# A change to a kernel

A Trainium2 kernel in Tile for eight cores. Each change is traced through the code before it is run; then its result is given, and at the end why.

## The inputs

From the reference program:

~~~python
kernel_name = 'mk_xattn_ffn_d2_seqx_r4_87c2b9'
~~~

The reference program's inputs, by name, type and shape, before any split over the cores:

~~~text
x: bfloat16 [16, 128, 256]
ctx_1024: bfloat16 [16, 128, 256]
L0_xattn_w_q: bfloat16 [256, 256]
L0_xattn_w_k: bfloat16 [256, 256]
L0_xattn_w_v: bfloat16 [256, 256]
L0_ffn_w12: bfloat16 [8, 1024, 256]
L0_ffn_w3: bfloat16 [8, 256, 512]
L0_ffn_gate_w: bfloat16 [8, 256]
L1_xattn_Wk: bfloat16 [16, 16]
L1_xattn_Wq: bfloat16 [16, 16]
L1_xattn_Wv: bfloat16 [16, 16]
L1_ffn_clip_x: bfloat16 [1]
L1_ffn_clip_down: bfloat16 [1]
L1_ffn_w_gate: bfloat16 [704, 256]
L1_ffn_w_up: bfloat16 [704, 256]
L1_ffn_w_down: bfloat16 [256, 704]
~~~

## The kernel

This version passes the check below.

~~~python
import numpy as np
import ml_dtypes
from contextlib import ExitStack
from concourse import mybir
BF = mybir.dt.bfloat16
F32 = mybir.dt.float32
F16 = mybir.dt.float16
AF = mybir.ActivationFunctionType
OP = mybir.AluOpType
AX = mybir.AxisListType
ET = mybir.EngineType
GROUP = [list(range(8))]
ALL = ("core_a", "core_b", "hbm")
MAGIC = 1536.0
NT = [128] * 5 + [64]
C = 128
def input_shard_spec():
    return {
        "x": (ALL, None, None),
        "ctx_1024": (ALL, None, None),
        "L0_ffn_w12": (ALL, None, None),
        "L0_ffn_w3": (ALL, None, None),
        "L1_ffn_w_gate": (ALL, None),
        "L1_ffn_w_up": (ALL, None),
        "L1_ffn_w_down": (ALL, None),
    }
def kernel(tc, ins, outs):
    nc = tc.nc
    V, A, P, G, S = nc.vector, nc.scalar, nc.tensor, nc.gpsimd, nc.sync
    bf = ml_dtypes.bfloat16
    eye = np.eye(128, dtype=np.float32)
    neg = np.triu(np.full((128, 128), -1e30, np.float32), 1)
    bd = np.kron(np.eye(8, dtype=np.float32), np.ones((16, 16), np.float32))
    i16 = np.zeros((128, 128), np.float32)
    i16[:16] = np.tile(np.eye(16, dtype=np.float32), (1, 8))
    iota = np.tile(np.arange(1, 129, dtype=np.float32), (128, 1))
    triu = np.triu(np.ones((128, 128), np.float32))
    rows = np.arange(128)
    hm = np.zeros((128, 8), np.float32)
    for h in range(4):
        hm[:, h] = (rows // 32 == h) & (rows % 32 < 16)
        hm[:, 4 + h] = (rows // 32 == h) & (rows % 32 == 16)
    ca_d = nc.inline_tensor(np.concatenate([eye, neg], axis=1).astype(bf))
    cb_d = nc.inline_tensor(np.concatenate([i16, iota, triu, bd], axis=1).astype(bf))
    cf_d = nc.inline_tensor(hm)
    with ExitStack() as es:
        sb = es.enter_context(tc.sbuf_pool(name="sb", bufs=1))
        wkp = es.enter_context(tc.sbuf_pool(name="wkp", bufs=3))
        ps = es.enter_context(tc.psum_pool(name="ps", bufs=4))
        psy = es.enter_context(tc.psum_pool(name="psy", bufs=1))
        es.enter_context(tc.manual_schedule(engines={ET.PE, ET.Activation, ET.DVE, ET.Pool, ET.SP}))
        def t_(shape, dt, name):
            return sb.tile(shape, dt, name=name)
        def pst(shape, dt=F32):
            return ps.tile(shape, dt, name="mm", tag="mm")
        def yt(i, shape, dt=F32):
            return psy.tile(shape, dt, name=f"y{i}", tag=f"y{i}")
        A.preload_act_table_set("natural_log_exp_and_others")
        xs = t_([128, 2, 256], BF, "xs")
        cx = t_([128, 2, 256], BF, "cx")
        CA = t_([128, 256], BF, "CA")
        CB = t_([128, 512], BF, "CB")
        CF = t_([128, 8], F32, "CF")
        S.dma_start(out=xs[:], in_=ins["x"].rearrange("b s d -> s b d"))
        A.dma_start(out=cx[:], in_=ins["ctx_1024"].rearrange("b s d -> s b d"))
        S.dma_start(out=CA[:], in_=ca_d[:])
        w12 = t_([128, 8, 256], BF, "w12")
        w3 = t_([128, 2, 512], BF, "w3")
        wv_ = ins["L0_ffn_w12"][0].rearrange("(k c p) d -> p c k d", p=128, k=2)
        w12v = w12[:].rearrange("p (c k) d -> p c k d", k=2)
        wq = t_([128, 2, 256], BF, "wq")
        wk = t_([128, 2, 256], BF, "wk")
        wvx = t_([128, 2, 272], BF, "wvx")
        def ld(eng, w, n):
            eng.dma_start(out=w, in_=ins[n].rearrange("(a p) h -> p a h", p=128))
        ld(S, wq[:], "L0_xattn_w_q")
        ld(S, wk[:], "L0_xattn_w_k")
        gw = t_([8, 256], BF, "gw")
        S.dma_start(out=gw[:], in_=ins["L0_ffn_gate_w"][:])
        S.dma_start(out=w12v[:, 0], in_=wv_[:, 0])
        S.dma_start(out=w3[:], in_=ins["L0_ffn_w3"][0].rearrange("(a p) h -> p a h", p=128))
        ld(S, wvx[:, :, 0:256], "L0_xattn_w_v")
        S.dma_start(out=w12v[:, 1], in_=wv_[:, 1])
        wS = t_([16, 3, 16], BF, "wS")
        for i, n in enumerate(("L1_xattn_Wk", "L1_xattn_Wq", "L1_xattn_Wv")):
            S.dma_start(out=wS[:, i, :], in_=ins[n][:])
        S.dma_start(out=CB[:], in_=cb_d[:])
        for c in range(2, 4):
            S.dma_start(out=w12v[:, c], in_=wv_[:, c])
        S.dma_start(out=CF[:], in_=cf_d[:])
        clip = t_([128, 2], BF, "clip")
        for i, n in enumerate(("L1_ffn_clip_x", "L1_ffn_clip_down")):
            S.dma_start(out=clip[:, i:i + 1], in_=ins[n][:].unsqueeze(0).to_broadcast([128, 1]))
        wgu = t_([88, 2, 256], BF, "wgu")
        for i, n in enumerate(("L1_ffn_w_gate", "L1_ffn_w_up")):
            S.dma_start(out=wgu[:, i, :], in_=ins[n][:])
        wdn = t_([32, 704], BF, "wdn")
        S.dma_start(out=wdn[:], in_=ins["L1_ffn_w_down"][:])
        identb, negm = CA[:, 0:128], CA[:, 128:256]
        i16f, iot, triu_b, bdm = [CB[:, i * 128:(i + 1) * 128] for i in range(4)]
        i16r = i16f[0:16]
        hmk = CF[:, 0:4]
        hom = CF[:, 4:8]
        eps = t_([128, 1], F32, "eps")
        G.memset(eps[:], 1e-5)
        ones_b = t_([128, 128], BF, "ones_b")
        G.memset(ones_b[:], 1.0)
        avg_b = t_([128, 128], BF, "avg_b")
        G.memset(avg_b[:], 1.0 / 256.0)
        BDk = t_([128, 8, 32], BF, "BDk")
        G.memset(BDk[:], 0.0)
        V1 = t_([128, 2, 16, 17], BF, "V1")
        G.memset(V1[:, :, :, 16:17], 1.0)
        hm_ = t_([128, 6], F32, "hm_")
        G.memset(hm_[:], 0.0)
        mg = t_([128, 1], F32, "mg")
        G.memset(mg[:], MAGIC)
        qsh = t_([128, 544], BF, "qsh")
        G.memset(qsh[:, 512:544], 0.0)
        xn3p = t_([128, 2, 16, 32], BF, "xn3p")
        G.memset(xn3p[:], 0.0)
        wrep = t_([16, 3, 8, 16], BF, "wrep")
        iox = t_([128, C, 8], BF, "iox")
        identf = t_([128, 128], F32, "identf")
        onesf = t_([128, 128], F32, "onesf")
        hh = t_([128, 6, 256], F32, "hh")
        sgs = t_([128, 6, 256], F32, "sgs")
        ups = t_([128, 2, 256], F32, "ups")
        cm = t_([128, 128], F16, "cm")
        def ln_stats(src, nm):
            st = t_([128, 2, 6], F32, nm + "st")
            mv = t_([128, 2, 2], F32, nm + "mv")
            lv = t_([128, 2], F32, nm + "lv")
            rs = t_([128, 2], F32, nm + "rs")
            def one(b):
                V.bn_stats(out=st[:, b, :], in_=src[:, b, :])
                V.bn_aggr(out=mv[:, b, :], in_=st[:, b, :])
                A.activation(lv[:, b:b + 1], mv[:, b, 1:2], AF.Ln, bias=eps[:])
                A.activation(rs[:, b:b + 1], lv[:, b:b + 1], AF.Exp, scale=-0.5)
            return mv, rs, one
        def ln_norm(src, dst, mv, rs, b, view=lambda a: a):
            V.tensor_scalar(dst, view(src[:, b, :]), mv[:, b, 0:1], rs[:, b:b + 1],
                            op0=OP.subtract, op1=OP.mult)
        def tr4(src, p, ident):
            for b in range(2):
                for a in range(2):
                    P.transpose(p[:, a, b * 128:(b + 1) * 128], src[:, b, a * 128:(a + 1) * 128], ident)
        wch = t_([128, 4, 768], BF, "wch")
        def wprep(c, ev1, ev2):
            pa = yt(c % 2, [128, 2, 2, 128], BF)
            for a in range(2):
                for k in range(2):
                    P.transpose(pa[:, a, k, :], w12v[:, c, k, a * 128:(a + 1) * 128], identb)
            pb = yt(2, [128, 2, 128], BF)
            for k in range(2):
                P.transpose(pb[:, k, :], w3[:, k, c * 128:(c + 1) * 128], identb)
            ev1(wch[:, c, 0:512], pa[:].rearrange("p a k h -> p (a k h)"))
            ev2(wch[:, c, 512:768], pb[:].rearrange("p k h -> p (k h)"))
        vcp = lambda o, i: V.tensor_copy(o, i)
        acp = lambda o, i: A.copy(o, i)
        def warm(n, bank):
            p = yt(bank, [128, 512])
            for _ in range(n):
                P.matmul(p[:], lhsT=ones_b[:], rhs=xs[:].rearrange("p a b -> p (a b)"), start=True, stop=True)
        def hilo(hi, lo, f):
            V.tensor_copy(hi, f)
            V.tensor_tensor(lo, f, hi, op=OP.subtract)
        W = [t_([128, 8, 768], BF, f"W{c}") for c in range(4)]
        QW = t_([128, 8, 544], BF, "QW")
        coll = tc.collective(replica_groups=GROUP, shared_outs=[w[:] for w in W] + [QW[:]], sems=5)
        cc = coll.__enter__()
        def share(c):
            cc.remote_dma_broadcast_einops(W[c][:], wch[:, c, :], remote_sem=cc.sems[c], repeat="R p f -> S p R f")
        xsT = t_([128, 2, 256], BF, "xsT")
        cxT = t_([128, 2, 256], BF, "cxT")
        kT = t_([128, 2, 256], BF, "kT")
        qT = t_([128, 2, 256], BF, "qT")
        v = t_([128, 2, 256], BF, "v")
        px = pst([128, 2, 256], BF)
        tr4(xs, px, identb)
        pc = pst([128, 2, 256], BF)
        tr4(cx, pc, identb)
        mv, rs, st1 = ln_stats(xs, "l1")
        st1(0)
        st1(1)
        V.tensor_copy(xsT[:], px[:])
        A.copy(cxT[:], pc[:])
        pw = pst([128, 256])
        for a in range(2):
            P.matmul(pw[:], lhsT=avg_b[:], rhs=wq[:, a, :], start=a == 0, stop=a == 1)
        wqc = t_([128, 2, 256], BF, "wqc")
        V.tensor_tensor(wqc[:], wq[:], pw[:].unsqueeze(1).to_broadcast([128, 2, 256]), op=OP.subtract)
        rs16 = t_([128, 2], F32, "rs16")
        V.tensor_scalar(rs16[:], rs[:], 1.0 / 16.0, None, op0=OP.mult)
        pk = pst([128, 2, 256])
        for m in range(2):
            for a in range(2):
                P.matmul(pk[:, m, :], lhsT=wk[:, a, m * 128:(m + 1) * 128], rhs=cxT[:, a, :],
                         start=a == 0, stop=a == 1)
        A.copy(kT[:], pk[:])
        gT = t_([128, 2, 8], BF, "gT")
        pgt = yt(3, [128, 2, 8], BF)
        for a in range(2):
            P.transpose(pgt[:, a, :], gw[:, a * 128:(a + 1) * 128], identb[0:8, 0:8])
        V.tensor_copy(gT[:], pgt[:])
        pq = pst([128, 2, 256])
        for m in range(2):
            for a in range(2):
                P.matmul(pq[:, m, :], lhsT=wqc[:, a, m * 128:(m + 1) * 128], rhs=xsT[:, a, :],
                         start=a == 0, stop=a == 1)
        V.tensor_copy(qT[:], pq[:])
        pgm = yt(3, [128, 8])
        for a in range(2):
            P.matmul(pgm[:], lhsT=avg_b[:], rhs=gT[:, a, :], start=a == 0, stop=a == 1)
        gcf = t_([128, 2, 8], F32, "gcf")
        ghl = t_([128, 2, 16], BF, "ghl")
        V.tensor_tensor(gcf[:], gT[:], pgm[:].unsqueeze(1).to_broadcast([128, 2, 8]), op=OP.subtract)
        hilo(ghl[:, :, 0:8], ghl[:, :, 8:16], gcf[:])
        wprep(0, acp, acp)
        share(0)
        sc = pst([128, 2, 128])
        for b in range(2):
            bs = slice(b * 128, (b + 1) * 128)
            P.matmul(sc[:, b, :], lhsT=identb, rhs=negm, start=True, stop=False)
            for a in range(2):
                P.matmul(sc[:, b, :], lhsT=qT[:, a, bs], rhs=kT[:, a, bs], start=False, stop=a == 1)
        nmx = t_([128, 2], F32, "nmx")
        nmr = t_([128, 2], F32, "nmr")
        V.tensor_reduce(out=nmx[:], in_=sc[:], axis=AX.X, op=OP.max, negate=True)
        V.tensor_tensor(nmr[:], nmx[:], rs16[:], op=OP.mult)
        pr = t_([128, 2, 128], BF, "pr")
        ssum = t_([128, 2], F32, "ssum")
        for b in range(2):
            A.activation(pr[:, b, :], sc[:, b, :], AF.Exp, scale=rs16[:, b:b + 1], bias=nmr[:, b:b + 1],
                         accum_out=ssum[:, b:b + 1])
        wvT = t_([128, 2, 256], BF, "wvT")
        pwt = pst([128, 2, 256], BF)
        for dc in range(2):
            for a in range(2):
                P.transpose(pwt[:, a, dc * 128:(dc + 1) * 128], wvx[:, dc, a * 128:(a + 1) * 128], identb)
        V.tensor_copy(wvT[:], pwt[:])
        pgx = yt(3, [128, 2, 8])
        for b in range(2):
            for i, (hl, a) in enumerate(((0, 0), (0, 1), (1, 0), (1, 1))):
                P.matmul(pgx[:, b, :], lhsT=xsT[:, a, b * 128:(b + 1) * 128], rhs=ghl[:, a, hl * 8:hl * 8 + 8],
                         start=i == 0, stop=i == 3)
        xsg = t_([128, 2, 8], F32, "xsg")
        V.tensor_copy(xsg[:], pgx[:])
        wprep(1, acp, acp)
        share(1)
        pwg = yt(3, [128, 2, 16])
        for dc in range(2):
            for a in range(2):
                P.matmul(pwg[:, dc, :], lhsT=wvT[:, a, dc * 128:(dc + 1) * 128], rhs=ghl[:, a, :],
                         start=a == 0, stop=a == 1)
        wgh = t_([128, 2, 16], F32, "wgh")
        wgf = t_([128, 2, 8], F32, "wgf")
        V.tensor_copy(wgh[:], pwg[:])
        V.tensor_tensor(wgf[:], wgh[:, :, 0:8], wgh[:, :, 8:16], op=OP.add)
        hilo(wvx[:, :, 256:264], wvx[:, :, 264:272], wgf[:])
        rsum = t_([128, 2], F32, "rsum")
        V.reciprocal(rsum[:], ssum[:])
        pT = t_([128, 2, 128], BF, "pT")
        pp = pst([128, 2, 128], BF)
        for b in range(2):
            P.transpose(pp[:, b, :], pr[:, b, :], identb)
        V.tensor_copy(pT[:], pp[:])
        vgh = t_([128, 2, 16], F32, "vgh")
        vgf = t_([128, 2, 8], F32, "vgf")
        vg = t_([128, 2, 16], BF, "vg")
        pvs = [pst([128, 272]) for _ in range(2)]
        for b in range(2):
            for a in range(2):
                P.matmul(pvs[b][:], lhsT=cxT[:, a, b * 128:(b + 1) * 128], rhs=wvx[:, a, :],
                         start=a == 0, stop=a == 1)
        for b in range(2):
            V.tensor_copy(vgh[:, b, :], pvs[b][:, 256:272])
        V.tensor_tensor(vgf[:], vgh[:, :, 0:8], vgh[:, :, 8:16], op=OP.add)
        hilo(vg[:, :, 0:8], vg[:, :, 8:16], vgf[:])
        for b in range(2):
            A.copy(v[:, b, :], pvs[b][:, 0:256])
        pga = yt(3, [128, 2, 8])
        for b in range(2):
            for i in range(2):
                P.matmul(pga[:, b, :], lhsT=pT[:, b, :], rhs=vg[:, b, i * 8:i * 8 + 8], start=i == 0, stop=i == 1)
        po = pst([128, 2, 256])
        for b in range(2):
            P.matmul(po[:, b, :], lhsT=pT[:, b, :], rhs=v[:, b, :], start=True, stop=True)
        wprep(2, acp, acp)
        share(2)
        wprep(3, acp, acp)
        share(3)
        x1 = t_([128, 2, 256], F32, "x1")
        gsb = t_([128, 2, 8], F32, "gsb")
        m8 = t_([128, 2, 8], F32, "m8")
        sel = t_([128, 2, 8], BF, "sel")
        for b in range(2):
            V.scalar_tensor_tensor(gsb[:, b, :], pga[:, b, :], rsum[:, b:b + 1], xsg[:, b, :], op0=OP.mult, op1=OP.add)
        for b in range(2):
            V.max(out=m8[:, b, :], in_=gsb[:, b, :])
        V.tensor_tensor(sel[:], gsb[:], m8[:, :, 1:2].to_broadcast([128, 2, 8]), op=OP.is_ge)
        for b in range(2):
            V.scalar_tensor_tensor(x1[:, b, :], po[:, b, :], rsum[:, b:b + 1], xs[:, b, :],
                                   op0=OP.mult, op1=OP.add)
        rk = yt(3, [128, 2, 8])
        P.matmul(rk[:, 0, :], lhsT=triu_b, rhs=sel[:, 0, :], start=True, stop=True)
        P.matmul(rk[:, 1, :], lhsT=triu_b, rhs=sel[:, 1, :], start=True, stop=False)
        P.matmul(rk[:, 1, :], lhsT=ones_b[:], rhs=sel[:, 0, :], start=False, stop=True)
        slot = t_([128, 2, 8], BF, "slot")
        V.tensor_tensor(slot[:], rk[:], sel[:], op=OP.mult)
        G.tensor_copy(wrep[:], wS[:].unsqueeze(2).to_broadcast([16, 3, 8, 16]))
        G.tensor_copy(iox[:], iot.unsqueeze(2).to_broadcast([128, C, 8]))
        G.tensor_copy(identf[:], identb)
        G.memset(onesf[:], 1.0)
        G.memset(hh[:, 5, :], 0.0)
        G.memset(cm[:], -MAGIC)
        mv, rs, st1 = ln_stats(x1, "l2")
        st1(0)
        st1(1)
        mrs = t_([128, 2], F32, "mrs")
        V.scalar_tensor_tensor(mrs[:], mv[:, :, 0], -1.0, rs[:], op0=OP.mult, op1=OP.mult)
        xn2 = t_([128, 2, 256], BF, "xn2")
        for b in range(2):
            A.activation(xn2[:, b, :], x1[:, b, :], AF.Identity, scale=rs[:, b:b + 1], bias=mrs[:, b:b + 1])
        A.preload_act_table_set("silu_and_others")
        Pm = t_([128, 2, C, 8], BF, "Pm")
        for b in range(2):
            V.tensor_tensor(Pm[:, b], iox[:], slot[:, b, :].unsqueeze(1).to_broadcast([128, C, 8]), op=OP.is_equal)
        BDv = t_([128, 128], BF, "BDv")
        KTp = t_([128, 4, 256], BF, "KTp")
        KM = t_([128, 4, 2, 4, 128], BF, "KM")
        def prep_bd():
            p = pst([128, 2, 128])
            r2 = lambda i: wrep[:, i].rearrange("p a b -> p (a b)")
            P.matmul(p[:, 0, :], lhsT=r2(0), rhs=r2(1), start=True, stop=True)
            P.matmul(p[:, 1, :], lhsT=r2(2), rhs=i16r, start=True, stop=True)
            V.scalar_tensor_tensor(BDk[:, :, 0:16], p[:, 0, :].rearrange("p (h d) -> p h d", d=16), 0.25,
                                   bdm.rearrange("p (h d) -> p h d", d=16), op0=OP.mult, op1=OP.mult)
            V.tensor_tensor(BDv[:], p[:, 1, :], bdm, op=OP.mult)
        def prep_kt(a):
            p = pst([128, 2, 256])
            for s in range(2):
                P.matmul(p[:, s, :], lhsT=BDk[:, 4 * s:4 * s + 4, :].rearrange("p a b -> p (a b)"), rhs=cxT[:, a, :],
                         start=True, stop=True)
            A.copy(KTp[:, 2 * a:2 * a + 2, :], p[:])
        def prep_km():
            for j in range(4):
                for h in range(4):
                    G.tensor_scalar(KM[:, j, :, h, :], KTp[:, j, :].rearrange("p (b k) -> p b k", b=2),
                                    hmk[:, h:h + 1], hom[:, h:h + 1], op0=OP.mult, op1=OP.add)
        def prep_v():
            p = pst([128, 2, 256])
            for b in range(2):
                for a in range(2):
                    P.matmul(p[:, b, a * 128:(a + 1) * 128], lhsT=cxT[:, a, b * 128:(b + 1) * 128], rhs=BDv[:],
                             start=True, stop=True)
            A.copy(V1[:, :, :, 0:16], p[:].rearrange("p b (h d) -> p b h d", d=16))
        prep_bd()
        prep_kt(0)
        prep_kt(1)
        prep_v()
        xg = t_([128, 2, 8, C], BF, "xg")
        def dispatch(g, a):
            p = pst([128, 4, C])
            for b in range(2):
                P.matmul(p[:], lhsT=xn2[:, b, a * 128:(a + 1) * 128],
                         rhs=Pm[:, b, :, g * 4:g * 4 + 4].rearrange("p c e -> p e c"), start=b == 0, stop=b == 1)
            (acp if a == 0 else vcp)(xg[:, a, g * 4:g * 4 + 4, :], p[:])
        for g in range(2):
            for a in range(2):
                dispatch(g, a)
        prep_km()
        z = t_([128, 2], F32, "z")
        th = t_([128, 2], F32, "th")
        p2 = t_([128, 2], F32, "p2")
        wa = t_([128, 2, 8], F32, "wa")
        wg = t_([128, 2, 8], BF, "wg")
        def gates1():
            V.tensor_tensor(z[:], m8[:, :, 0], m8[:, :, 1], op=OP.subtract)
            V.tensor_tensor(z[:], z[:], rs[:], op=OP.mult)
            A.activation(th[:], z[:], AF.Tanh, scale=0.5)
        def gates2():
            V.tensor_scalar(p2[:], th[:], -0.5, 0.5, op0=OP.mult, op1=OP.add)
            for b in range(2):
                V.tensor_scalar(wa[:, b, :], gsb[:, b, :], m8[:, b, 0:1], th[:, b:b + 1], op0=OP.is_ge, op1=OP.mult)
                V.tensor_scalar(wa[:, b, :], wa[:, b, :], p2[:, b:b + 1], None, op0=OP.add)
            V.tensor_tensor(wg[:], sel[:], wa[:], op=OP.mult)
        PmT = t_([128, 2, 8, 128], BF, "PmT")
        Pw = t_([128, 2, C, 8], BF, "Pw")
        def weigh(b):
            V.tensor_tensor(Pw[:, b], Pm[:, b], wg[:, b, :].unsqueeze(1).to_broadcast([128, C, 8]), op=OP.mult)
        def pmt(b, g):
            p = pst([128, 4, 128], BF)
            for e in range(4):
                P.transpose(p[:, e, :], Pw[:, b, :, g * 4 + e], identb)
            A.copy(PmT[:, b, g * 4:g * 4 + 4], p[:])
        flag = t_([1, 1], mybir.dt.int32, "flag")
        cmx = t_([1, 1], F32, "cmx")
        nmx4 = t_([4, 2], F32, "nmx4")
        nm1 = t_([1, 1], F32, "nm1")
        f1 = t_([1, 1], F32, "f1")
        sq = t_([128, 4, 256], BF, "sq")
        selb = t_([128, 4], BF, "selb")
        def bound1():
            V.tensor_copy(selb[:], hmk)
            V.tensor_tensor(sq[:], KTp[:], KTp[:], op=OP.mult)
        def bound2(i):
            p = pst([4, 512])
            P.matmul(p[:], lhsT=selb[:], rhs=sq[:, 2 * i:2 * i + 2, :], start=True, stop=True)
            V.tensor_reduce(out=nmx4[:, i:i + 1], in_=p[:], axis=AX.X, op=OP.max)
        def bound3():
            p = pst([1, 2, 8])
            for i in range(2):
                P.matmul(p[:, 0, 4 * i:4 * i + 4], lhsT=nmx4[:, i:i + 1], rhs=identf[0:4, 0:4], start=True, stop=True)
            for b in range(2):
                P.matmul(p[:, 1, :], lhsT=ones_b[:, 0:1], rhs=sel[:, b, :], start=b == 0, stop=b == 1)
            V.tensor_reduce(out=nm1[:], in_=p[:, 0, :], axis=AX.X, op=OP.max)
            V.tensor_reduce(out=cmx[:], in_=p[:, 1, :], axis=AX.X, op=OP.max)
            V.tensor_scalar(f1[:], cmx[:], C + 0.5, None, op0=OP.is_gt)
            V.scalar_tensor_tensor(flag[:], nm1[:], 24.0, f1[:], op0=OP.is_gt, op1=OP.add)
        qam = t_([88, 2], F32, "qam")
        qsc = t_([88, 2], F32, "qsc")
        qiv = t_([88, 2], F32, "qiv")
        qu = t_([88, 2, 256], F16, "qu")
        qq = t_([88, 2, 256], BF, "qq")
        dam = t_([32, 2], F32, "dam")
        dsc = t_([32, 1], F32, "dsc")
        div = t_([32, 1], F32, "div")
        du = t_([32, 704], F16, "du")
        dq = t_([32, 704], BF, "dq")
        def q_amax(i):
            V.tensor_reduce(out=qam[:, i:i + 1], in_=wgu[:, i, :], axis=AX.X, op=OP.max, apply_absolute_value=True)
        def d_amax(i):
            V.tensor_reduce(out=dam[:, i:i + 1], in_=wdn[:, i * 352:(i + 1) * 352], axis=AX.X, op=OP.max,
                            apply_absolute_value=True)
        def q_scale():
            V.tensor_scalar(qsc[:], qam[:], 1.0 / 127.0, None, op0=OP.mult)
            V.reciprocal(qiv[:], qsc[:])
        def d_scale():
            V.tensor_tensor(dsc[:], dam[:, 0:1], dam[:, 1:2], op=OP.max)
            V.tensor_scalar(dsc[:], dsc[:], 1.0 / 127.0, None, op0=OP.mult)
            V.reciprocal(div[:], dsc[:])
        def q_up():
            for i in range(2):
                A.activation(qu[:, i, :], wgu[:, i, :], AF.Identity, scale=qiv[:, i:i + 1], bias=mg[0:88])
        def d_up():
            V.tensor_scalar(du[:], wdn[:], div[:], MAGIC, op0=OP.mult, op1=OP.add)
        def q_down(i):
            V.tensor_scalar(qq[:, i, :], qu[:, i, :], MAGIC, qsc[:, i:i + 1], op0=OP.subtract, op1=OP.mult)
        def d_down():
            d3 = du[:].rearrange("p (r i) -> p r i", r=8)
            V.tensor_scalar(dq[:, 0:640].rearrange("p (j r i) -> p r j i", j=5, r=8),
                            d3[:, :, 0:80].rearrange("p r (j i) -> p r j i", j=5), MAGIC, dsc[:],
                            op0=OP.subtract, op1=OP.mult)
            V.tensor_scalar(dq[:, 640:704].rearrange("p (r i) -> p r i", r=8), d3[:, :, 80:88], MAGIC, dsc[:],
                            op0=OP.subtract, op1=OP.mult)
        def q_tr():
            p = pst([128, 4, 88], BF)
            for i in range(2):
                for a in range(2):
                    P.transpose(p[:, i * 2 + a, :], qq[:, i, a * 128:(a + 1) * 128], identb[0:88, 0:88])
            A.copy(qsh[:, 0:352], p[:].rearrange("p a i -> p (a i)"))
        def d_tr():
            p = pst([128, 6, 32], BF)
            for j in range(6):
                P.transpose(p[0:NT[j], j, :], dq[:, 128 * j:128 * j + NT[j]], identb[0:32, 0:32])
            A.copy(qsh[:, 352:512], p[:, 0:5, :].rearrange("p a i -> p (a i)"))
            A.copy(qsh[0:64, 512:544], p[0:64, 5, :])
        scl = t_([128, 2], F32, "scl")
        idscl = t_([128, 2, 128], F32, "idscl")
        def prep_scl():
            A.activation(scl[:], clip[:], AF.Tanh, scale=0.5)
            V.tensor_scalar(scl[:], scl[:], 0.5 / 127.0, 0.5 / 127.0, op0=OP.mult, op1=OP.add)
            for i in range(2):
                V.tensor_scalar(idscl[:, i, :], identf[:], scl[:, i:i + 1], None, op0=OP.mult)
        def many(*fs):
            def f():
                for g in fs:
                    g()
            return f
        L = lambda f, *a: (lambda: f(*a))
        fill = [
            gates1, gates2, L(weigh, 0), L(weigh, 1),
            many(L(pmt, 0, 0), L(q_amax, 0)), many(L(pmt, 0, 1), L(q_amax, 1)),
            many(L(pmt, 1, 0), q_scale, L(d_amax, 0)), many(L(pmt, 1, 1), L(d_amax, 1)), many(d_scale, q_up),
            many(L(q_down, 0), d_up), many(L(q_down, 1), d_down), many(q_tr, prep_scl), many(d_tr, bound1),
            many(L(bound2, 0), L(bound2, 1)), bound3,
        ]
        y = [yt(i, [128, 2, 256]) for i in range(4)]
        steps = [(c, ep) for c in range(4) for ep in range(4)]
        hds = {}
        for c in range(4):
            cc.wait_inc(cc.sems[c], 16, acquire=[W[c][:]])
        def front(i):
            c, ep = steps[i]
            hp = pst([128, 2, 2, C])
            for e in range(2):
                for k in range(2):
                    for a in range(2):
                        o = a * 256 + k * 128
                        P.matmul(hp[:, e, k, :], lhsT=W[c][:, 2 * ep + e, o:o + 128], rhs=xg[:, a, 2 * ep + e, :],
                                 start=a == 0, stop=a == 1)
            sl = wkp.tile([128, 2, C], BF, name="sl")
            A.activation(sl[:], hp[:, :, 0, :], AF.Silu)
            hd = wkp.tile([128, 2, C], BF, name="hd")
            V.tensor_tensor(hd[:], sl[:], hp[:, :, 1, :], op=OP.mult)
            hds[i] = hd
        ysb = t_([128, 8, 256], BF, "ysb")
        def back(i):
            c, ep = steps[i]
            for e in range(2):
                P.matmul(y[ep][:, e, :], lhsT=hds[i][:, e, :], rhs=W[c][:, 2 * ep + e, 512:768],
                         start=(c == 0 and e == 0), stop=(c == 3 and e == 1), skip_group_check=True)
            if c == 3:
                for e in range(2):
                    (acp if e == 0 else vcp)(ysb[:, 2 * ep + e, :], y[ep][:, e, :])
        for i in range(16):
            front(i)
            if i >= 2:
                back(i - 2)
            if i < len(fill):
                fill[i]()
            if i == 12:
                cc.remote_dma_broadcast_einops(QW[:], qsh[:], remote_sem=cc.sems[4], repeat="R p f -> S p R f")
                cc.wait_inc(cc.sems[4], 16, acquire=[QW[:]])
                coll.__exit__(None, None, None)
        GU = t_([128, 4, 704], BF, "GU")
        for q in range(4):
            G.tensor_copy(GU[:, q, 0:640].rearrange("p (j r i) -> p r j i", j=5, r=8),
                          QW[:, :, q * 88:q * 88 + 80].rearrange("p r (j i) -> p r j i", j=5))
            G.tensor_copy(GU[:, q, 640:704].rearrange("p (r i) -> p r i", r=8), QW[:, :, q * 88 + 80:q * 88 + 88])
        rv = nc.values_load(flag[0:1, 0:1], min_val=0, max_val=2,
                            skip_runtime_bounds_check_because="a sum of two comparisons")
        back(14)
        back(15)
        A.preload_act_table_set("natural_log_exp_and_others")
        x2 = t_([128, 2, 256], F32, "x2")
        def combine(base):
            pm = [pst([128, 256]) for _ in range(2)]
            for e in range(8):
                for b in range(2):
                    P.matmul(pm[b][:], lhsT=PmT[:, b, e, :], rhs=ysb[:, e, :], start=e == 0, stop=e == 7)
            for b in range(2):
                V.tensor_tensor(x2[:, b, :], pm[b][:], base[:, b, :], op=OP.add)
        combine(x1)
        warm(6, 0)
        def overflow():
            A.preload_act_table_set("silu_and_others")
            V.tensor_scalar(slot[:], slot[:], float(C), None, op0=OP.subtract)
            for b in range(2):
                V.tensor_tensor(Pm[:, b], iox[:], slot[:, b, :].unsqueeze(1).to_broadcast([128, C, 8]), op=OP.is_equal)
                weigh(b)
                for g in range(2):
                    pmt(b, g)
            for g in range(2):
                for a in range(2):
                    dispatch(g, a)
            for e in range(8):
                yo = yt(e % 4, [128, 256])
                for c in range(4):
                    hp = pst([128, 2, C])
                    for k in range(2):
                        for a in range(2):
                            o = a * 256 + k * 128
                            P.matmul(hp[:, k, :], lhsT=W[c][:, e, o:o + 128], rhs=xg[:, a, e, :], start=a == 0, stop=a == 1)
                    sl = wkp.tile([128, 2, C], BF, name="sl")
                    hd = wkp.tile([128, 2, C], BF, name="hd")
                    A.activation(sl[:, 0, :], hp[:, 0, :], AF.Silu)
                    V.tensor_tensor(hd[:, 0, :], sl[:, 0, :], hp[:, 1, :], op=OP.mult)
                    P.matmul(yo[:], lhsT=hd[:, 0, :], rhs=W[c][:, e, 512:768], start=c == 0, stop=c == 3)
                vcp(ysb[:, e, :], yo[:])
            A.preload_act_table_set("natural_log_exp_and_others")
            combine(x2)
        x3 = t_([128, 2, 256], F32, "x3")
        PT = [t_([128, 16, 128], BF, f"PT{b}") for b in range(2)]
        xp3 = [t_([128, 4, 128], BF, f"xp3{b}") for b in range(2)]
        rc = t_([128, 2, 16, 1], F32, "rc")
        tmp = t_([128, 2, 16, 16], F32, "tmp")
        def trp(b, j):
            p = pst([128, 128], BF)
            P.transpose(p[:], xn3p[:, b, 4 * j:4 * j + 4, :].rearrange("p a b -> p (a b)"), identb)
            (acp if j % 2 else vcp)(xp3[b][:, j, :], p[:])
        def scores(b, j):
            p = yt(j, [128, 4, 128]) if b == 0 else pst([128, 4, 128])
            for h in range(4):
                P.matmul(p[:, h, :], lhsT=KM[:, j, b, h, :], rhs=xp3[b][:, j, :], start=True, stop=True)
            A.activation(PT[b][:, 4 * j:4 * j + 4, :], p[:], AF.Exp)
        xn4 = t_([128, 2, 256], F32, "xn4")
        st4 = t_([128, 2, 2, 6], F32, "st4")
        mv4 = t_([128, 2, 2], F32, "mv4")
        lv4 = t_([128, 2], F32, "lv4")
        rs4 = t_([128, 2], F32, "rs4")
        m42 = t_([128, 2], F32, "m42")
        m4 = t_([128, 1], F32, "m4")
        def ln4(b):
            V.bn_aggr(out=mv4[:, b, :], in_=st4[:, b])
            A.activation(lv4[:, b:b + 1], mv4[:, b, 1:2], AF.Ln, bias=eps[:])
            A.activation(rs4[:, b:b + 1], lv4[:, b:b + 1], AF.Exp, scale=-0.5)
            ln_norm(x3, xn4[:, b, :], mv4, rs4, b)
            V.tensor_reduce(out=m42[:, b:b + 1], in_=xn4[:, b, :], axis=AX.X, op=OP.max, apply_absolute_value=True)
        def attend(b):
            for g in range(2):
                p = yt(2 * b + g, [128, 8, 17])
                hs = slice(8 * g, 8 * g + 8)
                for h in range(8):
                    P.matmul(p[:, h, :], lhsT=PT[b][:, 8 * g + h, :], rhs=V1[:, b, 8 * g + h, :], start=True, stop=True)
                gs = slice(128 * g, 128 * g + 128)
                V.reciprocal(rc[:, b, hs], p[:, :, 16:17])
                V.tensor_tensor(tmp[:, b, hs], p[:, :, 0:16], rc[:, b, hs].to_broadcast([128, 8, 16]), op=OP.mult)
                V.tensor_tensor(x3[:, b, gs], tmp[:, b, hs].rearrange("p a b -> p (a b)"), x2[:, b, gs], op=OP.add)
                V.bn_stats(out=st4[:, b, g, :], in_=x3[:, b, gs])
                if b:
                    warm(3, g)
            if b == 0:
                ln4(0)
        def stage3(shift):
            mv, rs, st1 = ln_stats(x2, "l3" + "ab"[shift])
            norm = lambda b: ln_norm(x2, xn3p[:, b, :, 0:16], mv, rs, b, lambda a: a.rearrange("p (h d) -> p h d", d=16))
            st1(0)
            st1(1)
            for b in range(2):
                norm(b)
                for j in range(4):
                    trp(b, j)
                if shift:
                    for j in range(4):
                        p = yt(j, [128, 4, 128])
                        P.matmul(p[:], lhsT=xp3[b][:, j, :], rhs=KM[:, j, b], start=True, stop=True)
                        V.tensor_reduce(out=xn3p[:, b, 4 * j:4 * j + 4, 16:17], in_=p[:], axis=AX.X, op=OP.max,
                                        negate=True)
                    for j in range(4):
                        trp(b, j)
                for j in range(4):
                    scores(b, j)
            for b in range(2):
                attend(b)
        with tc.If(rv != 0, preferred_fallthrough_block=False) as cmp:
            overflow()
            stage3(True)
        with cmp.Else():
            stage3(False)
        def global_max(m, nm):
            p = pst([128, 128])
            P.matmul(p[:], lhsT=m[:].to_broadcast([128, 128]), rhs=idscl[:, int(nm == "g2"), :], start=True, stop=True)
            if nm == "g1":
                pd_init(0)
                pd_init(1)
            mm = t_([128, 1], F32, nm + "mm")
            V.tensor_reduce(out=mm[:], in_=p[:], axis=AX.X, op=OP.max)
            ev = t_([128, 8, 1], F32, nm + "ev")
            with tc.collective(replica_groups=GROUP, shared_outs=[ev[:]], sems=1) as cc:
                (r,) = cc.sems
                cc.remote_dma_broadcast_einops(ev[:], mm[:], remote_sem=r, repeat="R p f -> S p R f")
                cc.wait_inc(r, 16, acquire=[ev[:]])
            gm = t_([128, 1], F32, nm + "gm")
            V.tensor_reduce(out=gm[:], in_=ev[:].rearrange("p r f -> p (r f)"), axis=AX.X, op=OP.max)
            return gm
        xp = yt(2, [128, 2, 256])
        ln4(1)
        A.preload_act_table_set("silu_and_others")
        V.tensor_tensor(m4[:], m42[:, 0:1], m42[:, 1:2], op=OP.max)
        tr4(xn4, xp, identf)
        pd = [yt(b, [128, 256]) for b in range(2)]
        def pd_init(b):
            for j in range(6):
                n = NT[j]
                P.matmul(pd[b][:], lhsT=cm[0:n, :], rhs=QW[0:n, :, 352 + 32 * j:384 + 32 * j], start=j == 0, stop=False,
                         skip_group_check=True)
        gm = global_max(m4, "g1")
        sx = gm
        isx = t_([128, 1], F32, "isx")
        V.reciprocal(isx[:], sx[:])
        xu = t_([128, 2, 256], F16, "xu")
        xq = t_([128, 2, 256], BF, "xq")
        A.activation(xu[:, 0, :], xp[:, 0, :], AF.Copy, bias=MAGIC, scale=isx[:])
        V.tensor_scalar(xu[:, 1, :], xp[:, 1, :], isx[:], MAGIC, op0=OP.mult, op1=OP.add)
        V.tensor_scalar(xu[:], xu[:], MAGIC + 127.0, MAGIC - 128.0, op0=OP.min, op1=OP.max)
        V.tensor_scalar(xq[:], xu[:], MAGIC, None, op0=OP.subtract)
        ev_ = {}
        def mm_gu(j):
            n = NT[j]
            p = pst([128, 2, 256])
            for k in range(2):
                for a in range(2):
                    P.matmul(p[0:n, k, :], lhsT=GU[:, k * 2 + a, 128 * j:128 * j + n], rhs=xq[:, a, :],
                             start=a == 0, stop=a == 1)
            sg = sgs[:, j, :]
            A.activation(sg[0:n], p[0:n, 0, :], AF.Silu, scale=sx[0:n])
            if j in (1, 3):
                A.activation(ups[:, j // 2, :], p[:, 1, :], AF.Copy, scale=sx[:])
                G.tensor_tensor(hh[:, j, :], ups[:, j // 2, :], sg, op=OP.mult)
            ev_[j] = p
        def mul(j):
            n = NT[j]
            V.scalar_tensor_tensor(hh[0:n, j, :], ev_[j][0:n, 1, :], sx[0:n], sgs[0:n, j, :], op0=OP.mult, op1=OP.mult)
        def red(j):
            n = NT[j]
            V.tensor_reduce(out=hm_[0:n, j:j + 1], in_=hh[0:n, j, :], axis=AX.X, op=OP.max, apply_absolute_value=True)
        for f, j in ((mm_gu, 0), (mul, 0), (mm_gu, 1), (mm_gu, 2), (mul, 2), (red, 0), (mm_gu, 3), (red, 1), (mm_gu, 4), (mul, 4),
                     (red, 2), (mm_gu, 5), (mul, 5), (red, 3), (red, 4), (red, 5)):
            f(j)
        m5 = t_([128, 1], F32, "m5")
        V.tensor_reduce(out=m5[:], in_=hm_[:], axis=AX.X, op=OP.max)
        gm2 = global_max(m5, "g2")
        sh = gm2
        ish = t_([128, 1], F32, "ish")
        V.reciprocal(ish[:], sh[:])
        hu = t_([128, 6, 256], F16, "hu")
        ob = t_([128, 2, 256], BF, "ob")
        order = (0, 1, 4, 5, 2, 3)
        for j0, j1, on in ((0, 2, 0), (2, 4, 1), (4, 6, 0)):
            if on:
                A.activation(hu[:, j0:j1], hh[:, j0:j1], AF.Copy, bias=MAGIC, scale=ish[:])
            else:
                V.tensor_scalar(hu[:, j0:j1], hh[:, j0:j1], ish[:], MAGIC, op0=OP.mult, op1=OP.add)
                V.tensor_scalar(hu[:, j0:j1], hu[:, j0:j1], MAGIC + 127.0, MAGIC - 128.0, op0=OP.min, op1=OP.max)
        V.tensor_scalar(hu[:, 2:4], hu[:, 2:4], MAGIC + 127.0, MAGIC - 128.0, op0=OP.min, op1=OP.max)
        def down(b, js):
            for j in js:
                n = NT[j]
                P.matmul(pd[b][:], lhsT=hu[0:n, j, b * 128:(b + 1) * 128], rhs=QW[0:n, :, 352 + 32 * j:384 + 32 * j],
                         start=False, stop=j == order[-1], skip_group_check=True)
        for js in (order[0:2], order[2:4]):
            for b in range(2):
                down(b, js)
        for b in range(2):
            down(b, order[4:])
            V.scalar_tensor_tensor(ob[:, b, :], pd[b][:], sh[:], x3[:, b, :], op0=OP.mult, op1=OP.add)
        eo = t_([128, 8, 512], BF, "eo")
        with tc.collective(replica_groups=GROUP, shared_outs=[eo[:]], sems=1) as cc:
            (r,) = cc.sems
            cc.remote_dma_broadcast_einops(eo[:], ob[:].rearrange("p a b -> p (a b)"), remote_sem=r,
                                           repeat="R p f -> S p R f")
            cc.wait_inc(r, 16, acquire=[eo[:]])
        S.dma_start(out=outs[0].rearrange("(r a) p d -> p r a d", a=2),
                    in_=eo[:].rearrange("p r (a d) -> p r a d", a=2))
~~~

## The check

Each version is built for the chip and then run in the instruction-level simulator with its race detector on. The run must end, and the outputs must be finite and agree with the reference within bounds. A version can fail by a data race, a semaphore race, a deadlock, NaN or inf, wrong values, a read of memory that it has not written, or a refusal by the build. The simulator fills memory that was never written with NaN and refuses most reads of bytes that still belong to an earlier tile. Tile gives a tile its slot at its first write; tiles of one tag take their slots in the order in which the code first writes them, while other ready work may be reordered; a deadlock over slots is found when the kernel is built.

## Change 1, to the kernel above

~~~diff
--- before.py
+++ after.py
@@ -158,10 +158,12 @@
             ev2(wch[:, c, 512:768], pb[:].rearrange("p k h -> p (k h)"))
         vcp = lambda o, i: V.tensor_copy(o, i)
         acp = lambda o, i: A.copy(o, i)
-        def warm(n, bank):
-            p = yt(bank, [128, 512])
+        wb = [None]
+        def warm(n):
+            if wb[0] is None:
+                wb[0] = yt(3, [128, 512])
             for _ in range(n):
-                P.matmul(p[:], lhsT=ones_b[:], rhs=xs[:].rearrange("p a b -> p (a b)"), start=True, stop=True)
+                P.matmul(wb[0][:], lhsT=ones_b[:], rhs=xs[:].rearrange("p a b -> p (a b)"), start=True, stop=True)
         def hilo(hi, lo, f):
             V.tensor_copy(hi, f)
             V.tensor_tensor(lo, f, hi, op=OP.subtract)
@@ -543,7 +545,7 @@
             for b in range(2):
                 V.tensor_tensor(x2[:, b, :], pm[b][:], base[:, b, :], op=OP.add)
         combine(x1)
-        warm(6, 0)
+        warm(6)
         def overflow():
             A.preload_act_table_set("silu_and_others")
             V.tensor_scalar(slot[:], slot[:], float(C), None, op0=OP.subtract)
@@ -556,7 +558,7 @@
                 for a in range(2):
                     dispatch(g, a)
             for e in range(8):
-                yo = yt(e % 4, [128, 256])
+                yo = yt(e % 3, [128, 256])
                 for c in range(4):
                     hp = pst([128, 2, C])
                     for k in range(2):
@@ -576,12 +578,13 @@
         xp3 = [t_([128, 4, 128], BF, f"xp3{b}") for b in range(2)]
         rc = t_([128, 2, 16, 1], F32, "rc")
         tmp = t_([128, 2, 16, 16], F32, "tmp")
-        def trp(b, j):
-            p = pst([128, 128], BF)
-            P.transpose(p[:], xn3p[:, b, 4 * j:4 * j + 4, :].rearrange("p a b -> p (a b)"), identb)
-            (acp if j % 2 else vcp)(xp3[b][:, j, :], p[:])
+        def trp(b, j0, j1, eng):
+            p = pst([128, j1 - j0, 128], BF)
+            for j in range(j0, j1):
+                P.transpose(p[:, j - j0, :], xn3p[:, b, 4 * j:4 * j + 4, :].rearrange("p a b -> p (a b)"), identb)
+            eng(xp3[b][:, j0:j1, :], p[:])
         def scores(b, j):
-            p = yt(j, [128, 4, 128]) if b == 0 else pst([128, 4, 128])
+            p = yt(j, [128, 4, 128]) if b == 0 and j < 3 else pst([128, 4, 128])
             for h in range(4):
                 P.matmul(p[:, h, :], lhsT=KM[:, j, b, h, :], rhs=xp3[b][:, j, :], start=True, stop=True)
             A.activation(PT[b][:, 4 * j:4 * j + 4, :], p[:], AF.Exp)
@@ -592,48 +595,59 @@
         rs4 = t_([128, 2], F32, "rs4")
         m42 = t_([128, 2], F32, "m42")
         m4 = t_([128, 1], F32, "m4")
-        def ln4(b):
-            V.bn_aggr(out=mv4[:, b, :], in_=st4[:, b])
+        def ln4a(b):
+            V.bn_aggr(out=mv4[:, b, :], in_=st4[:, b, 0:2 if b else 1])
             A.activation(lv4[:, b:b + 1], mv4[:, b, 1:2], AF.Ln, bias=eps[:])
             A.activation(rs4[:, b:b + 1], lv4[:, b:b + 1], AF.Exp, scale=-0.5)
+        def ln4b(b):
             ln_norm(x3, xn4[:, b, :], mv4, rs4, b)
+        def ln4c(b):
             V.tensor_reduce(out=m42[:, b:b + 1], in_=xn4[:, b, :], axis=AX.X, op=OP.max, apply_absolute_value=True)
-        def attend(b):
-            for g in range(2):
-                p = yt(2 * b + g, [128, 8, 17])
-                hs = slice(8 * g, 8 * g + 8)
-                for h in range(8):
-                    P.matmul(p[:, h, :], lhsT=PT[b][:, 8 * g + h, :], rhs=V1[:, b, 8 * g + h, :], start=True, stop=True)
-                gs = slice(128 * g, 128 * g + 128)
+        def av(b, h0, h1, bank):
+            p = yt(bank, [128, h1 - h0, 17])
+            for h in range(h0, h1):
+                P.matmul(p[:, h - h0, :], lhsT=PT[b][:, h, :], rhs=V1[:, b, h, :], start=True, stop=True)
+            hs, gs = slice(h0, h1), slice(16 * h0, 16 * h1)
+            def f1():
                 V.reciprocal(rc[:, b, hs], p[:, :, 16:17])
-                V.tensor_tensor(tmp[:, b, hs], p[:, :, 0:16], rc[:, b, hs].to_broadcast([128, 8, 16]), op=OP.mult)
+            def f2():
+                V.tensor_tensor(tmp[:, b, hs], p[:, :, 0:16], rc[:, b, hs].to_broadcast([128, h1 - h0, 16]), op=OP.mult)
+            def f3():
                 V.tensor_tensor(x3[:, b, gs], tmp[:, b, hs].rearrange("p a b -> p (a b)"), x2[:, b, gs], op=OP.add)
-                V.bn_stats(out=st4[:, b, g, :], in_=x3[:, b, gs])
-                if b:
-                    warm(3, g)
-            if b == 0:
-                ln4(0)
+            def f4():
+                V.bn_stats(out=st4[:, b, h0 // 8, :], in_=x3[:, b, gs])
+            return f1, f2, f3, f4
         def stage3(shift):
             mv, rs, st1 = ln_stats(x2, "l3" + "ab"[shift])
             norm = lambda b: ln_norm(x2, xn3p[:, b, :, 0:16], mv, rs, b, lambda a: a.rearrange("p (h d) -> p h d", d=16))
             st1(0)
             st1(1)
-            for b in range(2):
-                norm(b)
-                for j in range(4):
-                    trp(b, j)
-                if shift:
+            norm(0)
+            norm(1)
+            if shift:
+                for b in range(2):
+                    trp(b, 0, 4, vcp)
                     for j in range(4):
-                        p = yt(j, [128, 4, 128])
+                        p = pst([128, 4, 128])
                         P.matmul(p[:], lhsT=xp3[b][:, j, :], rhs=KM[:, j, b], start=True, stop=True)
                         V.tensor_reduce(out=xn3p[:, b, 4 * j:4 * j + 4, 16:17], in_=p[:], axis=AX.X, op=OP.max,
                                         negate=True)
-                    for j in range(4):
-                        trp(b, j)
+            trp(0, 0, 2, vcp)
+            trp(0, 2, 4, acp)
+            trp(1, 0, 4, vcp)
+            for b in range(2):
                 for j in range(4):
                     scores(b, j)
-            for b in range(2):
-                attend(b)
+            a1, a2, a3, a4 = av(0, 0, 16, 0)
+            warm(3)
+            b1, b2, b3, b4 = av(1, 0, 8, 1)
+            warm(3)
+            c1, c2, c3, c4 = av(1, 8, 16, 2)
+            warm(6)
+            for f in (a1, a2, a3, b1, a4, b2, L(ln4a, 0), b3, b4, c1, L(ln4b, 0), c2, L(ln4c, 0), c3, c4, L(ln4a, 1)):
+                f()
+            ln4b(1)
+            ln4c(1)
         with tc.If(rv != 0, preferred_fallthrough_block=False) as cmp:
             overflow()
             stage3(True)
@@ -645,6 +659,9 @@
             if nm == "g1":
                 pd_init(0)
                 pd_init(1)
+                warm(2)
+            else:
+                warm(6)
             mm = t_([128, 1], F32, nm + "mm")
             V.tensor_reduce(out=mm[:], in_=p[:], axis=AX.X, op=OP.max)
             ev = t_([128, 8, 1], F32, nm + "ev")
@@ -656,7 +673,6 @@
             V.tensor_reduce(out=gm[:], in_=ev[:].rearrange("p r f -> p (r f)"), axis=AX.X, op=OP.max)
             return gm
         xp = yt(2, [128, 2, 256])
-        ln4(1)
         A.preload_act_table_set("silu_and_others")
         V.tensor_tensor(m4[:], m42[:, 0:1], m42[:, 1:2], op=OP.max)
         tr4(xn4, xp, identf)
@@ -696,6 +712,7 @@
         def red(j):
             n = NT[j]
             V.tensor_reduce(out=hm_[0:n, j:j + 1], in_=hh[0:n, j, :], axis=AX.X, op=OP.max, apply_absolute_value=True)
+        wb[0] = None
         for f, j in ((mm_gu, 0), (mul, 0), (mm_gu, 1), (mm_gu, 2), (mul, 2), (red, 0), (mm_gu, 3), (red, 1), (mm_gu, 4), (mul, 4),
                      (red, 2), (mm_gu, 5), (mul, 5), (red, 3), (red, 4), (red, 5)):
             f(j)
~~~

### Trace

1. The hunks in diff order.
 - `warm(n)` loses its bank argument and keeps one tile in `wb[0]`, tag y3, [128,512] F32.
 - The call after `combine(x1)` becomes `warm(6)`.
 - Overflow uses `yt(e % 3)`, so tags y0 to y2.
 - `trp` takes a range of j and an evacuating function. `scores` takes y0 to y2 for b=0 and j<3, and a `ps` slot otherwise.
 - `ln4` splits into `ln4a`, `ln4b` and `ln4c`. `attend` becomes `av`, returning four closures. `st4` for b=0 uses one group.
 - `stage3` is reordered, with `warm` calls between the `av` calls, and takes in `ln4b(1)` and `ln4c(1)`.
 - `global_max` gains `warm(2)` or `warm(6)`. `ln4(1)` after the If is removed.
 - `wb[0] = None` is placed before the gate/up loop.

2. Who holds y3, and can two tiles want it at once? [128,512] F32 is 2048 bytes, exactly one bank. The pools hold 4 + 4 banks, unchanged. Before `warm(6)` the y3 holder is `y[3]`, last read by the copies in `back(15)`. `combine(x1)` reads the `ysb` that those copies write, and PE runs it before `warm(6)`, so `y[3]` is finished. Later y3 candidates: overflow e=0..7 gives 0,1,2,0,1,2,0,1; `scores` has j<3; `av` uses banks 0, 1, 2; `xp` uses y2; `pd` uses y0 and y1. None is y3. The second `yt(3)` comes only after `wb[0] = None`, at the g2 `warm(6)`. The last access of the first tile is the g1 `warm(2)`, which is earlier on PE. No slot cycle forms on y3.

3. Is the warm tile first written inside one branch only? `wb[0]` is created and written by `warm(6)` before `with tc.If`, so neither branch takes the slot; both only rewrite it, and the g1 call rewrites it after the join. Its operands `ones_b` and `xs` have single-use names with `bufs=1` and stay loaded. Each matmul has `start=True, stop=True` and nothing reads the bank, so no other engine meets PE there. The Trainium skill's PSUM page says matmuls start and complete in program order, so the repeated writes are ordered.

4. The new `trp`. For j0=0, j1=2 the tile is [128,2,128] BF, 512 bytes; for 0..4 it is 1024 bytes. Transposes go to columns 0, 128, 256, 384 at `j - j0`; for (2,4) they go to 0 and 1. The copy targets `xp3[b][:, j0:j1, :]`, of matching shape. The same PSUM page says a 2-byte transpose writes aligned pairs where runs are even and unit-step; 128-element runs qualify. The first copy is on V and the second on A, each from its own tile and so its own bank. The two halves of `xp3[0]` are disjoint, and all four j are covered for both b.

5. Slots in `stage3(False)`. `ps` takers in order: `trp` three times, then `scores(0,3)`, then `scores(1,0..3)`. The fifth taker waits for the first V copy, the sixth for the A copy, the seventh for the second V copy, and the eighth for the Exp of `scores(0,3)`. V's queue is norm(0), norm(1), copy, copy; A's is copy and then the Exps in j order. PE issues `trp` and then `scores` in the same order. Every wait points backward, so nothing closes a cycle.

6. The shift branch. For b=0: `trp(0,0,4,vcp)`, then four matmuls into `ps`, then four reductions into column 16 of `xn3p`. The fourth matmul is the fifth taker, and its slot's earlier tile is drained by a V copy that precedes the reductions on V. Column 16 is zero in the first pass from the `G.memset(xn3p[:], 0.0)`, and `norm` writes only 0:16. After both b loops the three common `trp` calls read the shifted rows, so `scores` sees the shift. Running norm(1) before b=0's shift touches another b slice. The bound is computed on the same operands as before.

7. Overflow with three banks: `yo` for e=3 takes y0 after `vcp(ysb[:, 0, :], yo[:])` for e=0. That copy precedes e=3 on V and needs only earlier PE work. `scores(0,0)` then takes y0 after e=6, y1 after e=7, y2 after e=5. Closed.

8. `av` shapes. `av(0,0,16,0)`: p is [128,16,17], 272 F32, 1088 bytes, one bank. h=0, 7 and 15 write columns 0..16, 119..135 and 255..271. hs is 0:16, gs is 0:256. `av(1,0,8,1)`: gs 0:128; `av(1,8,16,2)`: gs 128:256, `h - h0` 0..7. Each matmul is a complete group, so a later start that clears bits costs nothing. The y0, y1 and y2 score tiles were drained by Exps, and PT is needed by these matmuls anyway. The three tiles sit in three tags, so deferring f1 and f2 cannot collide.

9. Does the interleaving break a dependence? The list is a1 a2 a3 b1 a4 b2 ln4a(0) b3 b4 c1 ln4b(0) c2 ln4c(0) c3 c4 ln4a(1), then ln4b(1), ln4c(1). a4 follows a3; ln4a(0) follows a4; ln4a(1) follows b4 and c4. Each f2 follows its f1, and each f3 its f2. Tracing order is therefore producer before consumer throughout. The closures' `f1` is local to `av`, so the tile `f1` used by `bound3` is not rebound.

10. Statistics: is an unwritten `st4` entry read? `0:2 if b else 1` parses as the slice 0 to (2 if b else 1). For b=0 it is 0:1; a4 writes `st4[:, 0, 0, :]` over 256 columns, as `ln_stats` also does in one call. For b=1, b4 writes index 0 (0//8) and c4 index 1 (8//8), and both are read. `st4[:, 0, 1]` is unwritten but unread. Mean and variance are over 256 columns in both cases.

11. The removed `ln4(1)`. Its work now ends both branches, so `m42[:, 1:2]` and `xn4[:, 1]` are written before `m4` and `tr4`. Ln and Exp run under the natural-log set: it is preloaded before `combine(x1)` and again at the end of overflow. Silu is preloaded after the join.

12. The tail. `xp` takes y2 after c2, `pd` takes y0 after a2 and y1 after b2; all are earlier on V. In g1, the two `pd_init` calls precede `warm(2)`, whose starts clear bits only in y3's bank, so the open `pd` groups in y0 and y1 keep theirs. In g2, `warm(6)` goes to y3 while `pd` stays open in the other banks, so `down` still accumulates. The collectives and their semaphores are untouched.

13. Nothing found fails. The riskiest new access is the warm tile kept live across the If; it closes because `warm(6)` allocates it before the branch and `yt(e % 3)` and `j < 3` leave y3 alone. How the builder treats a PSUM tile spanning an If is the remaining doubt. The forecast is a pass.

Verdict before the run: it passes the check (chance of passing: 86 in 100).

### Result

The version passed the check.

## Why change 1 passed

A near version deadlocked:

~~~text
concourse.bass_interp.DeadlockException: Deadlock detected!
Tile y3_1067 (needed by I-1077, InstMatmult from kernel.py::572) is waiting for a slot of tag 'y3' (without tag= or offset=, a tile's tag is its name) of pool 'psy' (bufs=1); all of that tag's slots are held by y3_873.
If the tiles on a line above must be live at the same time, raise bufs= for their tag or give some of them another tag.
Core 0, ins I-1079, InstMatmult from kernel.py::567 deadlocked waiting for instruction I-1077, InstMatmult from kernel.py::572 to start in instruction I-1079
[cut]
~~~

From that version to this one:

~~~diff
--- before.py
+++ after.py
@@ -559,5 +559,5 @@
                     dispatch(g, a)
             for e in range(8):
-                yo = yt(e % 4, [128, 256])
+                yo = yt(e % 3, [128, 256])
                 for c in range(4):
                     hp = pst([128, 2, C])
~~~

The risk lies in keeping one y3 tile live. `psy` has `bufs=1`, so tag y3 has a single slot. `warm(6)` first writes `wb[0]` before `with tc.If`. That tile is written again by the `warm(3)`, `warm(3)` and `warm(6)` calls inside `stage3`, and by `warm(2)` in the g1 `global_max`. Its slot therefore cannot be released until after the branch.

Any other y3 tile first written in between would wait for accesses that come later in the code. `yo = yt(e % 3, [128, 256])` keeps `overflow` on y0, y1 and y2. `j < 3` does the same for `scores`, and `av` uses banks 0, 1 and 2. `wb[0] = None` then makes the g2 warm-up take a fresh tile after the old tile's last write.

The near version differs only in `yt(e % 4, ...)`. Its e = 3 asks for y3, and the message says that `y3_1067`, needed by the matmul I-1077, waits for a slot held by `y3_873`. Counted from the hunk header, kernel.py line 572 is the `yo` matmul, and e = 3 is the first pass to ask for y3. The holder is the warm tile: it is the only earlier y3 tile with accesses still to come, the `warm` calls in `stage3` and in g1. The rule comes from the message, with the stated check: all slots of the tag are held, and a slot is taken at first write.

On a chip. No chip run of this version is shown, and a pass in the simulator leaves that open.

The trace in hindsight. The forecast was right. Step 2 decided it: it lists every y3 candidate, finds overflow on banks 0,1,2,0,1,2,0,1, and places the second `yt(3)` after `wb[0] = None`. Step 7 confirms the three-bank rotation, and step 13 names the same line as the protection. Recounted: the warm tile is 2048 bytes, the `av` tile of 16 heads is 272 F32 or 1088 bytes, and the fifth `ps` taker reuses the first slot. 

The pass settles step 13's open doubt: a PSUM tile first written before the If and rewritten in both arms and after the join is accepted by the build.

To carry over. When a scratch PSUM tile is kept live across a region in a pool with `bufs=1`, list every tile of the same tag first written between its first and last write, including those in a rarely taken If arm; where `manual_schedule` keeps such a tile's first write ahead of the live tile's later writes on the same engine, as here on PE, one such tile deadlocks the build.
